# A change to a kernel

A Trainium2 kernel in Tile for eight cores. Each change is traced through the code before it is run; then its result is given, and at the end why.

## The inputs

From the reference program:

~~~python
kernel_name = 'mk_pixart_resid_d2_seqx_r8_27b010'
~~~

The reference program's inputs, by name, type and shape, before any split over the cores:

~~~text
x: bfloat16 [16, 128, 128]
ctx_1024: bfloat16 [16, 128, 128]
condB_tau: bfloat16 [16]
fside_BxS2_0: bfloat16 [16, 128]
L0_xcond_Wq: bfloat16 [128, 128]
L0_xcond_bq: bfloat16 [128]
L0_xcond_Wk: bfloat16 [128, 128]
L0_xcond_bk: bfloat16 [128]
L0_xcond_Wv: bfloat16 [128, 128]
L0_xcond_bv: bfloat16 [128]
L0_xcond_Wo: bfloat16 [128, 128]
L0_xcond_bo: bfloat16 [128]
L0_ffn_Wg: bfloat16 [128, 8]
L0_ffn_W1: bfloat16 [8, 128, 512]
L0_ffn_b1: bfloat16 [8, 512]
L0_ffn_W2: bfloat16 [8, 512, 128]
L0_ffn_b2: bfloat16 [8, 128]
L1_xcond_Wq: bfloat16 [128, 128]
L1_xcond_bq: bfloat16 [128]
L1_xcond_Wk: bfloat16 [128, 128]
L1_xcond_bk: bfloat16 [128]
L1_xcond_Wv: bfloat16 [128, 128]
L1_xcond_bv: bfloat16 [128]
L1_xcond_Wo: bfloat16 [128, 128]
L1_xcond_bo: bfloat16 [128]
L1_ffn_Wg: bfloat16 [128, 8]
L1_ffn_bg: bfloat16 [8]
L1_ffn_W1: bfloat16 [8, 128, 512]
L1_ffn_b1: bfloat16 [8, 512]
L1_ffn_W2: bfloat16 [8, 512, 128]
L1_ffn_b2: bfloat16 [8, 128]
~~~

## The kernel

This version passes the check below.

~~~python
import numpy as np
import ml_dtypes
import concourse.bass as bass
import concourse.tile as tile
from concourse import mybir
from concourse.replica_groups import get_cc_xor_peer_info
BF = mybir.dt.bfloat16
F32 = mybir.dt.float32
I32 = mybir.dt.int32
ACT = mybir.ActivationFunctionType
ALU = mybir.AluOpType
AX = mybir.AxisListType
B8 = ("core_a", "core_b", "hbm")
E = 8
SQ8 = 1.0 / float(np.sqrt(8.0))
def input_shard_spec():
    return {
        "x": (B8, None, None),
        "ctx_1024": (B8, None, None),
        "condB_tau": (B8,),
        "fside_BxS2_0": (B8, None),
    }
class Bank:
    def __init__(self, kind, shape, dt, name):
        self.kind, self.shape, self.dt, self.name = kind, shape, dt, name
        self.left, self.slot, self.end, self._t = 0, None, 0.0, None
    def __getitem__(self, i):
        return self._t[i]
class Op:
    def __init__(self, eng, dur, fn, deps, banks, bonus):
        self.eng, self.dur, self.fn, self.deps, self.banks, self.bonus = eng, dur, fn, deps, banks, bonus
        self.users, self.level, self.start, self.end, self.alts = [], 0.0, None, None, []
class Order:
    OUT = {"pe": 190.0, "act": 150.0, "dve": 140.0, "pool": 160.0, "dma": 0.0}
    SAME = {"pe": 0.0, "act": 130.0, "dve": 120.0, "pool": 60.0}
    def __init__(self, kinds, name="b"):
        self.name = name
        self.ops, self.last, self.readers, self.kinds = [], {}, {}, kinds
        self.n, self.given = 0, set()
        self.bonus = None
    def bank(self, kind, shape, dt=F32):
        self.n += 1
        return Bank(kind, shape, dt, f"{self.name}{kind}{self.n}")
    def ready(self, key, t):
        o = Op("dma", 0.0, None, [], [], 0.0)
        o.start = o.end = t
        self.last.setdefault(key, []).append(o)
    def op(self, eng, dur, fn, r=(), w=(), banks=(), alts=()):
        deps = []
        for k in list(r) + list(w):
            deps += self.last.get(k, [])
        for k in w:
            deps += self.readers.get(k, [])
        o = Op(eng, dur, fn, list(dict.fromkeys(deps)), list(banks), self.bonus)
        o.alts = list(alts)
        for d in o.deps:
            d.users.append(o)
        for k in r:
            assert k in self.last or k in self.given, k
            self.readers.setdefault(k, []).append(o)
        for k in w:
            self.last.setdefault(k, []).append(o)
            self.readers[k] = []
        for b in banks:
            b.left += 1
        self.ops.append(o)
        return o
    def order(self):
        seen, stack = set(), [(o, False) for o in self.ops]
        while stack:
            o, back = stack.pop()
            if back:
                o.lead = o.bonus if o.bonus is not None else max([u.lead for u in o.users], default=0.0)
                o.level = o.dur + max([u.level + (self.SAME[o.eng] if u.eng == o.eng else self.OUT[o.eng]) for u in o.users], default=0.0)
            elif id(o) not in seen:
                seen.add(id(o))
                stack.append((o, True))
                stack += [(u, False) for u in o.users if id(u) not in seen]
        for o in self.ops:
            o.level += o.lead
        free = {"pe": 0.0, "act": 1500.0, "dve": 800.0, "pool": 5500.0}
        slots = {k: [0.0] * n for k, n in self.kinds.items()}
        todo, done = list(self.ops), []
        while todo:
            cand = []
            for o in todo:
                if any(d.end is None for d in o.deps):
                    continue
                bank_t = 0.0
                for b in o.banks:
                    if b.slot is None:
                        bank_t = max(bank_t, min([s for s in slots[b.kind] if s is not None], default=1e18))
                if bank_t >= 1e18:
                    continue
                pickd = None
                for eng, dur, fn in [(o.eng, o.dur, o.fn)] + o.alts:
                    t = max(free[eng], bank_t)
                    if eng == "pe" and t < 5000.0:
                        dur *= 1.7
                    for d in o.deps:
                        t = max(t, d.end + (self.SAME[eng] if d.eng == eng else self.OUT[d.eng]))
                    if pickd is None or t + dur < pickd[0] + pickd[2]:
                        pickd = (t, eng, dur, fn)
                cand.append((pickd, o))
            assert cand, "no instruction can be ordered"
            first = min(cand, key=lambda c: c[0][0])
            near = [c for c in cand if c[0][1] == first[0][1] and c[0][0] <= first[0][0] + 20.0]
            (t, eng, dur, fn), o = max(near, key=lambda c: c[1].level)
            for b in o.banks:
                if b.slot is None:
                    b.slot = min((s, i) for i, s in enumerate(slots[b.kind]) if s is not None)[1]
                    slots[b.kind][b.slot] = None
            o.eng, o.dur, o.fn, o.start, o.end = eng, dur, fn, t, t + dur
            free[eng] = o.end
            for b in o.banks:
                b.left -= 1
                b.end = max(b.end, o.end + self.OUT[eng])
                if b.left == 0:
                    slots[b.kind][b.slot] = b.end
            todo.remove(o)
            done.append(o)
        return done
    def as_recorded(self):
        free = {k: list(range(n)) for k, n in self.kinds.items()}
        for o in self.ops:
            for b in o.banks:
                if b.slot is None:
                    b.slot = free[b.kind].pop(0)
                b.left -= 1
                if b.left == 0:
                    free[b.kind].append(b.slot)
        return self.ops
    def keep_busy(self, done, fn, start, share):
        res, end = [], start
        for o in done:
            if o.eng == "pe":
                stop = end + (o.start - 40.0 - end) * share
                while True:
                    dur = 107.0 if end < 5000.0 else 56.0
                    if end + dur > stop:
                        break
                    f = Op("pe", dur, fn, [], [], 0.0)
                    f.start, f.end = end, end + dur
                    res.append(f)
                    end += dur
                end = max(end, o.end)
            res.append(o)
        return res
def mmc(n):
    return max(25.0, 0.495 * n + 2.5)
def dps(n, ptr=0):
    return (62 + n) * 1.04 + 60 * ptr
def dsb(n, ptr=0):
    return (66 + n) * 1.04 + 60 * ptr
def aps(n, ptr=0):
    return (61 + n) * 0.833 + 93 * ptr
def asb(n, ptr=0):
    return (112 + n) * 0.833 + 93 * ptr
def kernel(tc, ins, outs):
    nc = tc.nc
    out = outs[0]
    pe, dve, act, pool, sp = nc.tensor, nc.vector, nc.scalar, nc.gpsimd, nc.sync
    tab = np.zeros((128, 132), np.float32)
    tab[:, 0:128] = np.eye(128)
    for p in range(128):
        tab[p, 128 + (p % 32) // 8] = 1.0
    tab_d = nc.inline_tensor(tab.astype(ml_dtypes.bfloat16), name="tab")
    KINDS = {"h": 4, "m": 3}
    BASE = {"h": 0, "m": 4, "fill": 7}
    S = Order(KINDS)
    with (
        tc.sbuf_pool(name="w", bufs=1) as wp,
        tc.psum_pool(name="ps", bufs=1) as ps,
        nc.allow_non_contiguous_dma(reason="small bias and per-key tables"),
    ):
        cnt = [0]
        kept, replay, scratch, mark = {}, {}, [], [False]
        def T(shape, dt=BF):
            key = (tuple(shape), dt)
            if key in replay and replay[key]:
                return replay[key].pop(0)
            cnt[0] += 1
            t = wp.tile(shape, dt, name=f"t{cnt[0]}")
            kept.setdefault(key, []).append(t)
            if mark[0]:
                scratch.append(t)
            return t
        hw_t, sw_t, q_t, hw_done = [190.0], [1500.0], [0.0], []
        def load(eng, key, out_, in_, nbytes):
            eng.dma_start(out=out_, in_=in_)
            x = max(7.0, nbytes / 340.0)
            if eng is pool:
                issue = sw_t[0]
                sw_t[0] += 520.0
            else:
                issue = hw_t[0]
                if len(hw_done) >= 8:
                    issue = max(issue, hw_done[-8])
                hw_t[0] = issue + 364.0
            st = max(issue + 1000.0, q_t[0])
            q_t[0] = st + x
            if eng is not pool:
                hw_done.append(st + x + 900.0)
            S.ready(key, st + x + 900.0)
        act.preload_act_table_set("natural_log_exp_and_others")
        KB = 1024
        x0, ctx, tabt = T([128, 2, 128]), T([128, 2, 128]), T([128, 132])
        ident = tabt[:, 0:128]
        WN = ("k", "q", "v", "o")
        wraw = [T([128, 4, 128]) for l in range(2)]
        tau, dlt, rows, dltb = T([128, 2]), T([128, 2]), T([1, 6, 128]), T([128, 2, 128])
        w1, wb, w2, wgr, wgb, b2 = {}, {}, {}, {}, {}, {}
        for l in range(2):
            w1[l], wb[l], w2[l] = T([128, E, 512]), T([128, E, 512]), T([128, E, 4, 128])
            wgr[l], wgb[l], b2[l] = T([128, E]), T([128, E]), T([E, 128])
            dve.memset(wgb[l][96:128], 0.0)
            dve.memset(wgr[l][96:128], 0.0)
        load(sp, "x0", x0[:], ins["x"].rearrange("b s d -> s b d"), 64 * KB)
        load(act, "ctx", ctx[:], ins["ctx_1024"].rearrange("b s d -> s b d"), 64 * KB)
        load(sp, "tab", tabt[:], tab_d[:], 33 * KB)
        load(act, "wr0k", wraw[0][:, 0, :], ins["L0_xcond_Wk"][:], 32 * KB)
        load(sp, "tau", tau[:], ins["condB_tau"][:].unsqueeze(0).to_broadcast([128, 2]), 4 * KB)
        load(act, "wr0q", wraw[0][:, 1, :], ins["L0_xcond_Wq"][:], 32 * KB)
        load(sp, "wr0v", wraw[0][:, 2, :], ins["L0_xcond_Wv"][:], 32 * KB)
        load(sp, "dlt", dlt[:], ins["fside_BxS2_0"].rearrange("b s -> s b"), 30 * KB)
        for i, n in enumerate(("bq", "bv", "bo")):
            load(pool, f"{n}0", rows[:, i, :], ins[f"L0_xcond_{n}"][:].unsqueeze(0), 256)
        load(sp, "wr0o", wraw[0][:, 3, :], ins["L0_xcond_Wo"][:], 32 * KB)
        for l in range(2):
            load(sp, f"b1{l}", w1[l][127:128], ins[f"L{l}_ffn_b1"][:].unsqueeze(0), 8 * KB)
            load(sp, f"wgr{l}", wgr[l][0:127, :], ins[f"L{l}_ffn_Wg"][0:127, :], 2 * KB)
            load(sp, f"wgb{l}", wgb[l][0:127, :], ins[f"L{l}_ffn_Wg"][127:128, :].to_broadcast([127, E]), 2 * KB)
            if l == 1:
                load(sp, "wgr1", wgr[1][127:128, :], ins["L1_ffn_bg"][:].unsqueeze(0), 16)
            if l == 1:
                load(sp, "dltb", dltb[:], ins["fside_BxS2_0"].rearrange("b s -> (b s)").unsqueeze(0).to_broadcast([128, 256]).rearrange("p (b s) -> p b s", b=2), 64 * KB)
            load(pool if l == 0 else sp, f"b2{l}", b2[l][:], ins[f"L{l}_ffn_b2"][:], 2 * KB)
            for h in range(2):
                es = slice(4 * h, 4 * h + 4)
                load(sp, f"w1{l}{h}", w1[l][0:127, es, :], ins[f"L{l}_ffn_W1"][es, 0:127].rearrange("e d f -> d e f"), 508 * KB)
                load(sp, f"wb{l}{h}", wb[l][0:127, es, :], ins[f"L{l}_ffn_W1"][es, 127:128, :].rearrange("e d f -> d e f").to_broadcast([127, 4, 512]), 508 * KB)
                load(sp, f"w2{l}{h}", w2[l][:, es], ins[f"L{l}_ffn_W2"][es].rearrange("e (p c) d -> p e c d", c=4), 512 * KB)
            if l == 0:
                for i, n in enumerate(WN):
                    load(sp, f"wr1{n}", wraw[1][:, i, :], ins[f"L1_xcond_W{n}"][:], 32 * KB)
                for i, n in enumerate(("bq", "bv", "bo")):
                    load(sp, f"{n}1", rows[:, 3 + i, :], ins[f"L1_xcond_{n}"][:].unsqueeze(0), 256)
        ones = T([1, 128])
        epst = T([128, 1], F32)
        dve.memset(ones[:], 1.0)
        dve.memset(epst[:], 1e-5)
        xnm = {}
        for l in range(2):
            for t in range(2):
                xnm[l, t] = T([128, 128])
                dve.memset(xnm[l, t][:, 127:128], 1.0)
        dltb_s, exact_bufs = None, None
        def evac(dst, src, n, half, **k):
            S.op("dve", dps(n // 2 if half else n), lambda: dve.tensor_copy(dst, src()), alts=[("act", aps(n), lambda: act.copy(dst, src()))], **k)
        exps = []
        def layernorm(tag, xk, xt, xn, w):
            st, mv, lv, rs, xnT = T([128, 6], F32), T([128, 2], F32), T([128, 1], F32), T([128, 1], F32), T([128, 128])
            S.op("dve", 202, lambda: dve.bn_stats(st[:], xt), r=xk, w=[tag + "st"])
            S.op("dve", 75, lambda: dve.bn_aggr(mv[:], st[:]), r=[tag + "st"], w=[tag + "mv"])
            exps.append(S.op("act", 188, lambda: act.activation(lv[:], mv[:, 1:2], ACT.Ln, bias=epst[:]), r=[tag + "mv"], w=[tag + "lv"]))
            exps.append(S.op("act", 94, lambda: act.activation(rs[:], lv[:], ACT.Exp, scale=-0.5), r=[tag + "lv"], w=[tag + "rs"]))
            S.op("dve", 256, lambda: dve.tensor_scalar(xn[:, 0:w], xt[:, 0:w], mv[:, 0:1], rs[:], ALU.subtract, ALU.mult), r=xk + [tag + "rs"], w=[tag + "xn"])
            p = S.bank("m", [128, 128], BF)
            S.op("pe", mmc(128), lambda: pe.transpose(p[:], xn[:], ident), r=[tag + "xn", "tab"], w=[tag + "p"], banks=[p])
            evac(xnT[:], lambda: p[:], 128, 1, r=[tag + "p"], w=[tag + "xnT"], banks=[p])
            return tag + "xnT", xnT
        tau_s, mtau, ed = T([128, 2], F32), T([128, 2, 4], F32), T([128, 2], F32)
        S.op("dve", 70, lambda: dve.tensor_scalar(tau_s[:], tau[:], SQ8, None, ALU.mult), r=["tau"], w=["tau_s"])
        for b in range(2):
            S.op("dve", 131, lambda b=b: dve.tensor_scalar(mtau[:, b, :], tabt[:, 128:132], tau_s[:, b : b + 1], None, ALU.mult), r=["tau_s", "tab"], w=[f"mtau{b}"])
        exps.append(S.op("act", 95, lambda: act.activation(ed[:], dlt[:], ACT.Exp, scale=SQ8), r=["dlt"], w=["ed"]))
        NOK = 66
        okt, edlo, edhi = T([128, NOK]), T([128, 2], F32), T([128, 2], F32)
        S.op("pool", 70, lambda: pool.tensor_scalar(edlo[:], ed[:], 1e-13, None, ALU.is_ge), r=["ed"], w=["edlo"])
        S.op("pool", 70, lambda: pool.tensor_scalar(edhi[:], ed[:], 1e13, None, ALU.is_le), r=["ed"], w=["edhi"])
        S.op("pool", 100, lambda: pool.tensor_tensor(okt[:, 64:66], edlo[:], edhi[:], ALU.mult), r=["edlo", "edhi"], w=["okt"])
        ctxT = T([128, 256])
        p_ctx = S.bank("m", [128, 256], BF)
        for b in range(2):
            S.op("pe", mmc(128), lambda b=b: pe.transpose(p_ctx[:, 128 * b : 128 * b + 128], ctx[:, b, :], ident), r=["ctx", "tab"], w=["ctxp"], banks=[p_ctx])
        evac(ctxT[:], lambda: p_ctx[:], 256, 1, r=["ctxp"], w=["ctxT"], banks=[p_ctx])
        wT = [T([128, 4, 128]) for l in range(2)]
        kz = T([128, 2, 2, 4, 128])
        vA = T([128, 2, 2, 16, 9])
        for l in range(2):
            S.op("dve", 100, lambda l=l: dve.tensor_copy(vA[:, l, :, :, 8], ed[:].unsqueeze(2).to_broadcast([128, 2, 16])), r=["ed"], w=[f"va{l}o"])
        def attn_weights(l):
            S.bonus = None
            for i, n in enumerate(WN):
                p = S.bank("m", [128, 128], BF)
                S.op("pe", mmc(128), lambda p=p, i=i: pe.transpose(p[:], wraw[l][:, i, :], ident), r=[f"wr{l}{n}", "tab"], w=[f"wtp{l}{n}"], banks=[p])
                evac(wT[l][:, i, :], lambda p=p: p[:], 128, 1, r=[f"wtp{l}{n}"], w=[f"wt{l}{n}"], banks=[p])
        def keys_values(l, exact=False):
            for b in range(2):
                p = S.bank("m", [128, 128])
                if not exact:
                    S.op("pe", mmc(128), lambda p=p, b=b: pe.matmul(p[:], wT[l][:, 0, :], ctxT[:, 128 * b : 128 * b + 128], start=True, stop=True), r=[f"wt{l}k", "ctxT"], w=[f"kp{l}{b}"], banks=[p])
                    S.op("dve", 602, lambda p=p, b=b: dve.tensor_tensor(kz[:, l, b], p[:].unsqueeze(1).to_broadcast([128, 4, 128]), mtau[:, b, :].unsqueeze(2).to_broadcast([128, 4, 128]), ALU.mult), r=[f"kp{l}{b}", f"mtau{b}"], w=[f"kz{l}{b}"], banks=[p])
                pv = S.bank("m", [128, 128])
                def vmm(pv=pv, b=b):
                    pe.matmul(pv[:], ones[:], rows[:, 3 * l + 1, :], start=True, stop=False)
                    pe.matmul(pv[:], ctxT[:, 128 * b : 128 * b + 128], wT[l][:, 2, :], start=False, stop=True)
                S.op("pe", 2 * mmc(128), vmm, r=[f"wt{l}v", "ctxT", f"bv{l}"], w=[f"vp{l}{b}"], banks=[pv])
                if exact:
                    S.op("act", 251, lambda pv=pv, b=b: act.copy(vA[:, l, b, :, 0:8], pv[:].rearrange("k (h e) -> k h e", e=8)), r=[f"vp{l}{b}"], w=[f"va{l}{b}"], banks=[pv])
                    continue
                S.op("act", 251, lambda pv=pv, b=b: act.activation(vA[:, l, b, :, 0:8], pv[:].rearrange("k (h e) -> k h e", e=8), ACT.Copy, scale=ed[:, b : b + 1]), r=[f"vp{l}{b}", "ed"], w=[f"va{l}{b}"], banks=[pv])
        LEAD = 2500.0
        def attention(l, b, xk, xin, xout, xok, exact=False):
            tag, mark[0] = f"a{l}{b}", True
            S.bonus = LEAD * (1 - b)
            xn = T([128, 128])
            nk, xnT = layernorm(tag, xk, xin, xn, 128)
            q = S.bank("m", [128, 128])
            S.op("pe", mmc(128), lambda: pe.matmul(q[:], rows[:, 3 * l, :], ones[:], start=True, stop=False), r=[f"bq{l}"], w=[tag + "q0"], banks=[q])
            S.op("pe", mmc(128), lambda: pe.matmul(q[:], wT[l][:, 1, :], xnT[:], start=False, stop=True), r=[f"wt{l}q", nk, tag + "q0"], w=[tag + "q"], banks=[q])
            qT, pT = T([128, 128]), T([128, 4, 4, 128])
            evac(qT[:], lambda: q[:], 128, 0, r=[tag + "q"], w=[tag + "qT"], banks=[q])
            scs = [S.bank("h", [128, 4, 128]) for g in range(4)]
            o = S.bank("m", [128, 16, 9])
            def score(gs):
                for j in range(4):
                    for g in gs:
                        r = slice(32 * g, 32 * g + 32)
                        kk = kz[r, l, b, j, :]
                        pe.matmul(scs[g][:, j, :], qT[r, :] if exact else kk, kk if exact else qT[r, :], start=True, stop=True, skip_group_check=True)
            for gs in ((0, 1), (2, 3)):
                S.op("pe", 8 * 58, lambda gs=gs: score(gs), r=[tag + "qT", f"kz{l}{b}"], w=[f"{tag}s{g}" for g in gs], banks=[scs[g] for g in gs])
            for g in range(4):
                if exact:
                    raw, cen, mx, ex = exact_bufs[g % 2]
                    S.op("dve", 600, lambda g=g, raw=raw: dve.tensor_tensor(raw[:], scs[g][:], dltb_s[:, b : b + 1, :].to_broadcast([128, 4, 128]), ALU.add), r=[f"{tag}s{g}", "dltb_s"], w=[f"{tag}raw{g}"], banks=[scs[g]])
                    S.op("dve", 600, lambda raw=raw, mx=mx: dve.reduce_max(mx[:], raw[:], axis=AX.X), r=[f"{tag}raw{g}"], w=[f"{tag}mx{g}"])
                    S.op("dve", 600, lambda raw=raw, cen=cen, mx=mx: dve.tensor_tensor(cen[:], raw[:], mx[:].unsqueeze(2).to_broadcast([128, 4, 128]), ALU.subtract), r=[f"{tag}raw{g}", f"{tag}mx{g}"], w=[f"{tag}cen{g}"])
                    exps.append(S.op("act", 478, lambda cen=cen, ex=ex: act.activation(ex[:], cen[:], ACT.Exp), r=[f"{tag}cen{g}"], w=[f"{tag}ex{g}"]))
                    tp = S.bank("m", [128, 4, 128], BF)
                    def flip(tp=tp, ex=ex):
                        for j in range(4):
                            pe.transpose(tp[:, j, :], ex[:, j, :], ident)
                    S.op("pe", 4 * 66, flip, r=[f"{tag}ex{g}"], w=[f"{tag}tp{g}"], banks=[tp])
                    S.op("act", 478, lambda g=g, tp=tp: act.copy(pT[:, g], tp[:]), r=[f"{tag}tp{g}"], w=[f"{tag}p{g}"], banks=[tp])
                else:
                    exps.append(S.op("act", 478, lambda g=g: act.activation(pT[:, g], scs[g][:], ACT.Exp), r=[f"{tag}s{g}"], w=[f"{tag}p{g}"], banks=[scs[g]]))
            for g in range(4):
                def pv(g=g):
                    for j in range(4):
                        h = 4 * g + j
                        pe.matmul(o[:, h, :], pT[:, g, j, :], vA[:, l, b, h, :], start=True, stop=True, skip_group_check=True)
                S.op("pe", 4 * 35, pv, r=[f"{tag}p{g}", f"va{l}{b}", f"va{l}o"], w=[tag + "o"], banks=[o])
            rd, ao, aoT = T([128, 16, 1], F32), T([128, 16, 8]), T([128, 128])
            S.op("dve", 165, lambda: dve.reciprocal(rd[:], o[:, :, 8:9]), r=[tag + "o"], w=[tag + "rd"], banks=[o])
            if not exact:
                lo, hi, at = T([128, 16], F32), T([128, 16], F32), 16 * (2 * l + b)
                S.op("pool", 70, lambda: pool.tensor_scalar(lo[:], rd[:, :, 0], 1e-30, None, ALU.is_ge), r=[tag + "rd"], w=[tag + "lo"])
                S.op("pool", 70, lambda: pool.tensor_scalar(hi[:], rd[:, :, 0], 1e15, None, ALU.is_le), r=[tag + "rd"], w=[tag + "hi"])
                S.op("pool", 100, lambda: pool.tensor_tensor(okt[:, at : at + 16], lo[:], hi[:], ALU.mult), r=[tag + "lo", tag + "hi"], w=["okt"])
            S.op("dve", 202, lambda: dve.tensor_tensor(ao[:], o[:, :, 0:8], rd[:].to_broadcast([128, 16, 8]), ALU.mult), r=[tag + "o", tag + "rd"], w=[tag + "ao"], banks=[o])
            p = S.bank("m", [128, 128], BF)
            S.op("pe", mmc(128), lambda: pe.transpose(p[:], ao[:].rearrange("q h e -> q (h e)"), ident), r=[tag + "ao"], w=[tag + "aop"], banks=[p])
            evac(aoT[:], lambda: p[:], 128, 1, r=[tag + "aop"], w=[tag + "aoT"], banks=[p])
            r = S.bank("m", [128, 128])
            S.op("pe", mmc(128), lambda: pe.matmul(r[:], ones[:], rows[:, 3 * l + 2, :], start=True, stop=False), r=[f"bo{l}", tag + "ao"], w=[tag + "r0"], banks=[r])
            S.op("pe", mmc(128), lambda: pe.matmul(r[:], aoT[:], wT[l][:, 3, :], start=False, stop=True), r=[tag + "aoT", f"wt{l}o", tag + "r0"], w=[tag + "r"], banks=[r])
            S.op("dve", 202, lambda: dve.tensor_tensor(xout, r[:], xin, ALU.add), r=[tag + "r"] + xk, w=[xok], banks=[r])
            mark[0] = False
        wg = {}
        def expert_weights(l):
            S.bonus = None
            for e in range(E):
                def sub(eng, e=e):
                    eng.tensor_tensor(w1[l][0:127, e], w1[l][0:127, e], wb[l][0:127, e], ALU.subtract)
                S.op("pool", 1050, lambda f=sub: f(pool), r=[f"w1{l}{e // 4}", f"wb{l}{e // 4}"], w=[f"we{l}{e}"], alts=[("dve", dsb(256), lambda f=sub: f(dve))] if l == 0 else [])
            wgf = T([128, E], F32)
            wg[l] = T([128, 2, E])
            S.op("pool", 155, lambda: pool.tensor_tensor(wgf[:], wgr[l][:], wgb[l][:], ALU.subtract), r=[f"wgr{l}", f"wgb{l}"], w=[f"wgf{l}"])
            S.op("pool", 130, lambda: pool.tensor_copy(wg[l][:, 0, :], wgf[:]), r=[f"wgf{l}"], w=[f"wgh{l}"])
            S.op("pool", 155, lambda: pool.tensor_tensor(wg[l][:, 1, :], wgf[:], wg[l][:, 0, :], ALU.subtract), r=[f"wgf{l}", f"wgh{l}"], w=[f"wg{l}"])
        def moe(l, t, xk, xin, xout, xok):
            tag, mark[0] = f"m{l}{t}", True
            S.bonus = LEAD * (1 - t)
            nk, xnT = layernorm(tag, xk, xin, xnm[l, t], 127)
            lg = S.bank("m", [128, E])
            def router():
                pe.matmul(lg[:], xnT[:], wg[l][:, 0, :], start=True, stop=False)
                pe.matmul(lg[:], xnT[:], wg[l][:, 1, :], start=False, stop=True)
            S.op("pe", 50, router, r=[nk, f"wg{l}"], w=[tag + "lg"], banks=[lg])
            top, sm, z, u, g0, gat = T([128, 8], F32), T([128, 1], F32), T([128, E], F32), T([128, E], F32), T([128, E], F32), T([128, E], F32)
            gb, gT = T([128, E]), T([E, 128])
            S.op("dve", 73, lambda: dve.max(top[:], lg[:]), r=[tag + "lg"], w=[tag + "top"], banks=[lg])
            S.op("dve", 69, lambda: dve.tensor_tensor(sm[:], top[:, 0:1], top[:, 1:2], ALU.add), r=[tag + "top"], w=[tag + "sm"])
            S.op("dve", 133, lambda: dve.tensor_scalar(z[:], lg[:], top[:, 1:2], None, ALU.max), r=[tag + "top", tag + "lg"], w=[tag + "z"], banks=[lg])
            if l == 0:
                exps.append(S.op("act", 193, lambda: act.activation(u[:], z[:], ACT.Exp, scale=-2.0, bias=sm[:]), r=[tag + "z", tag + "sm"], w=[tag + "u"]))
                u1 = T([128, E], F32)
                S.op("dve", 73, lambda: dve.tensor_scalar(u1[:], u[:], 1.0, 1e30, ALU.add, ALU.min), r=[tag + "u"], w=[tag + "u1"])
                S.op("dve", 119, lambda: dve.reciprocal(g0[:], u1[:]), r=[tag + "u1"], w=[tag + "g0"])
            else:
                sm2 = T([128, 1], F32)
                S.op("dve", 69, lambda: dve.tensor_scalar(sm2[:], sm[:], -0.5, None, ALU.mult), r=[tag + "sm"], w=[tag + "sm2"])
                S.op("act", 193, lambda: act.activation(u[:], z[:], ACT.Tanh, bias=sm2[:]), r=[tag + "z", tag + "sm2", "gelu"], w=[tag + "u"])
                S.op("dve", 73, lambda: dve.tensor_scalar(g0[:], u[:], 0.5, 0.5, ALU.mult, ALU.add), r=[tag + "u"], w=[tag + "g0"])
            S.op("dve", 138, lambda: dve.scalar_tensor_tensor(gat[:], lg[:], top[:, 1:2], g0[:], ALU.is_ge, ALU.mult), r=[tag + "lg", tag + "top", tag + "g0"], w=[tag + "gat"], banks=[lg])
            w1v = w1[l][:].rearrange("d e (p c) -> d e c p", c=4)
            prev = [xk, xin]
            for e in range(E):
                h = S.bank("h", [128, 4, 128])
                hT = T([128, 4, 128])
                he, ye = f"{tag}h{e}", f"{tag}y{e}"
                def up(h=h, e=e):
                    for c in range(4):
                        pe.matmul(h[:, c, :], w1v[:, e, c, :], xnT[:], start=True, stop=True, skip_group_check=True)
                S.op("pe", 4 * mmc(128), up, r=[nk, f"we{l}{e}", f"b1{l}"], w=[he], banks=[h])
                if l == 1:
                    S.op("act", 478, lambda h=h, hT=hT: act.activation(hT[:], h[:], ACT.Gelu), r=[he, "gelu"], w=[he + "T"], banks=[h])
                else:
                    S.op("act", 478, lambda h=h, hT=hT: act.activation(hT[:], h[:], ACT.Relu), r=[he], w=[he + "T"], banks=[h], alts=[("dve", 598, lambda h=h, hT=hT: dve.tensor_scalar(hT[:], h[:], 0.0, None, ALU.max))])
                y = S.bank("m", [128, 128])
                def down(y=y, hT=hT, e=e):
                    for c in range(4):
                        pe.matmul(y[:], hT[:, c, :], w2[l][:, e, c, :], start=(c == 0), stop=(c == 3), skip_group_check=True)
                S.op("pe", 4 * mmc(128), down, r=[he + "T", f"w2{l}{e // 4}"], w=[ye], banks=[y])
                last = e == E - 1
                acc = None if last else T([128, 128], F32)
                dst = xout if last else acc[:]
                S.op("dve", 263, lambda dst=dst, y=y, e=e, pv=prev[1]: dve.scalar_tensor_tensor(dst, y[:], gat[:, e : e + 1], pv, ALU.mult, ALU.add), r=prev[0] + [ye, tag + "gat"], w=[xok if last else ye + "a"], banks=[y])
                prev = [[ye + "a"], dst]
                if e == 3:
                    S.op("dve", 73, lambda: dve.tensor_copy(gb[:], gat[:]), r=[tag + "gat"], w=[tag + "gb"])
                    gp = S.bank("m", [E, 128], BF)
                    S.op("pe", 30, lambda: pe.transpose(gp[:], gb[:], ident), r=[tag + "gb"], w=[tag + "gp"], banks=[gp])
                    evac(gT[:], lambda: gp[:], 128, 1, r=[tag + "gp"], w=[tag + "gT"], banks=[gp])
                    bp = S.bank("m", [128, 128])
                    S.op("pe", mmc(128), lambda: pe.matmul(bp[:], gT[:], b2[l][:], start=True, stop=True), r=[tag + "gT", f"b2{l}"], w=[tag + "bp"], banks=[bp])
                    nx = T([128, 128], F32)
                    S.op("dve", 202, lambda nx=nx, pv=prev[1]: dve.tensor_tensor(nx[:], bp[:], pv, ALU.add), r=prev[0] + [tag + "bp"], w=[tag + "nx"], banks=[bp])
                    prev = [[tag + "nx"], nx[:]]
            mark[0] = False
        x1, x2, x3 = [[T([128, 128], F32) for t in range(2)] for i in (1, 2, 3)]
        x4 = [T([128, 128]) for t in range(2)]
        onesc, cnts, bad = T([128, 1]), T([1, 1], F32), T([1, 1], I32)
        dve.memset(onesc[:], 1.0)
        flag = []
        def network(exact):
            del exps[:]
            if not exact:
                attn_weights(0)
            keys_values(0, exact)
            for t in range(2):
                attention(0, t, ["x0"], x0[:, t, :], x1[t][:], f"x1{t}", exact)
            if not exact:
                expert_weights(0)
            for t in range(2):
                moe(0, t, [f"x1{t}"], x1[t][:], x2[t][:], f"x2{t}")
            if not exact:
                attn_weights(1)
            keys_values(1, exact)
            if not exact:
                expert_weights(1)
            for t in range(2):
                attention(1, t, [f"x2{t}"], x2[t][:], x3[t][:], f"x3{t}", exact)
            S.ready("gelu", 0.0)
            S.bonus = None
            pre = S.op("act", 1283, lambda: act.preload_act_table_set("gelu_and_others"), w=["gelu"])
            if not exact:
                S.bonus = 1e5
                p = S.bank("m", [1, NOK])
                S.op("pe", 50, lambda: pe.matmul(p[:], onesc[:], okt[:], start=True, stop=True), r=["okt"], w=["okp"], banks=[p])
                S.op("dve", 130, lambda: dve.reduce_sum(cnts[:], p[:], axis=AX.X), r=["okp"], w=["cnts"], banks=[p])
                S.op("dve", 70, lambda: dve.tensor_scalar(bad[:], cnts[:], -1.0, float(128 * NOK), ALU.mult, ALU.add), r=["cnts"], w=["bad"])
                S.bonus = 1e6
                S.op("pe", 1400, lambda: flag.append(nc.values_load(bad[:], min_val=0, max_val=128 * NOK)), r=["bad"], w=["flag"])
                S.bonus = None
            for t in range(2):
                moe(1, t, [f"x3{t}"], x3[t][:], x4[t][:], f"x4{t}")
            for o_ in exps:
                pre.deps.append(o_)
                o_.users.append(pre)
        def emit(order):
            for o_ in order:
                for b in o_.banks:
                    if b._t is None:
                        b._t = ps.tile(b.shape, b.dt, name=b.name, offset=2048 * (BASE[b.kind] + b.slot))
                o_.fn()
        network(False)
        every = [T([128, 8, 128]) for t in range(2)]
        for t in range(2):
            pool.memset(every[t][:], 0.0)
        zero = T([128, 128])
        dve.memset(zero[:], 0.0)
        fill_t = ps.tile([128, 512], F32, name="fill", offset=2048 * BASE["fill"])
        def fill():
            pe.matmul(fill_t[:, 0:128], zero[:], zero[:], start=True, stop=True)
        with tc.manual_schedule():
            emit(S.keep_busy(S.order(), fill, 500.0, 1.0))
        with tc.If(flag[0] > 0):
            S = Order(KINDS, "f")
            S.given = {"x0", "tab", "ctxT", "dltb", *(f"{k}{l}" for l in range(2) for k in ("bq", "bv", "bo", "wg", "b1", "b2")), *(f"wt{l}{n}" for l in range(2) for n in WN), *(f"we{l}{e}" for l in range(2) for e in range(E)), *(f"w2{l}{h}" for l in range(2) for h in range(2)), *(f"kz{l}{b}" for l in range(2) for b in range(2))}
            for key, ts in kept.items():
                replay[key] = [t_ for t_ in ts if t_ in scratch]
            dltb_s = T([128, 2, 128], F32)
            exact_bufs = [(T([128, 4, 128], F32), T([128, 4, 128], F32), T([128, 4], F32), T([128, 4, 128])) for i in range(2)]
            S.op("dve", 300, lambda: dve.tensor_scalar(dltb_s[:], dltb[:], SQ8, None, ALU.mult), r=["dltb"], w=["dltb_s"])
            for l in range(2):
                S.op("dve", 100, lambda l=l: dve.memset(vA[:, l, :, :, 8], 1.0), w=[f"va{l}o"])
            act.preload_act_table_set("natural_log_exp_and_others")
            network(True)
            emit(S.as_recorded())
        with tc.collective(replica_groups=[list(range(8))], shared_outs=[e_[:] for e_ in every], sems=2) as cc:
            for arm in tc.SwitchCoreId([mybir.EngineType.Pool]):
                rank = arm.logical % 8
                route = [get_cc_xor_peer_info(arm.logical - rank + r, r, node_id_4=arm.node_id_4) for r in range(8)]
                if rank:
                    to = route[rank]
                    for t in range(2):
                        cc.remote_dma(every[t][:, rank, :], x4[t][:], remote_sem=cc.sems[t], pid=to.peer_pid, routing_id=to.peer_routing_id, dma_engine_mask=to.peer_dma_mask)
                else:
                    cc.wait_entry_barrier(synchronizes=[e_[:] for e_ in every])
                    for t in range(2):
                        n = sum(bin(route[r].peer_dma_mask).count("1") for r in range(1, 8))
                        cc.wait_inc(cc.sems[t], n, acquire=[every[t][:]])
        o_v = out.rearrange("(r b) s d -> b s r d", r=8)
        for t in range(2):
            act.dma_start(out=o_v[t][:, 0, :], in_=x4[t][:])
            sp.dma_start(out=o_v[t][:, 1:8, :], in_=every[t][:, 1:8, :])
~~~

## The check

Each version is built for the chip and then run in the instruction-level simulator with its race detector on. The run must end, and the outputs must be finite and agree with the reference within bounds. A version can fail by a data race, a semaphore race, a deadlock, NaN or inf, wrong values, a read of memory that it has not written, or a refusal by the build. The simulator fills memory that was never written with NaN and refuses most reads of bytes that still belong to an earlier tile. Tile gives a tile its slot at its first write; tiles of one tag take their slots in the order in which the code first writes them, while other ready work may be reordered; a deadlock over slots is found when the kernel is built.

## Change 1, to the kernel above

~~~diff
--- before.py
+++ after.py
@@ -171,6 +171,7 @@
     with (
         tc.sbuf_pool(name="w", bufs=1) as wp,
         tc.psum_pool(name="ps", bufs=1) as ps,
+        tc.tile_pool(name="dr", bufs=1, space=bass.MemoryType.DRAM) as dp,
         nc.allow_non_contiguous_dma(reason="small bias and per-key tables"),
     ):
         cnt = [0]
@@ -441,7 +442,7 @@
                     prev = [[tag + "nx"], nx[:]]
             mark[0] = False
         x1, x2, x3 = [[T([128, 128], F32) for t in range(2)] for i in (1, 2, 3)]
-        x4 = [T([128, 128]) for t in range(2)]
+        x4 = T([128, 2, 128])
         onesc, cnts, bad = T([128, 1]), T([1, 1], F32), T([1, 1], I32)
         dve.memset(onesc[:], 1.0)
         flag = []
@@ -476,7 +477,7 @@
                 S.op("pe", 1400, lambda: flag.append(nc.values_load(bad[:], min_val=0, max_val=128 * NOK)), r=["bad"], w=["flag"])
                 S.bonus = None
             for t in range(2):
-                moe(1, t, [f"x3{t}"], x3[t][:], x4[t][:], f"x4{t}")
+                moe(1, t, [f"x3{t}"], x3[t][:], x4[:, t, :], f"x4{t}")
             for o_ in exps:
                 pre.deps.append(o_)
                 o_.users.append(pre)
@@ -487,9 +488,7 @@
                         b._t = ps.tile(b.shape, b.dt, name=b.name, offset=2048 * (BASE[b.kind] + b.slot))
                 o_.fn()
         network(False)
-        every = [T([128, 8, 128]) for t in range(2)]
-        for t in range(2):
-            pool.memset(every[t][:], 0.0)
+        every = dp.tile([16, 128, 128], BF, name="every", addr_space="Local")
         zero = T([128, 128])
         dve.memset(zero[:], 0.0)
         fill_t = ps.tile([128, 512], F32, name="fill", offset=2048 * BASE["fill"])
@@ -510,20 +509,15 @@
             act.preload_act_table_set("natural_log_exp_and_others")
             network(True)
             emit(S.as_recorded())
-        with tc.collective(replica_groups=[list(range(8))], shared_outs=[e_[:] for e_ in every], sems=2) as cc:
+        with tc.collective(replica_groups=[list(range(8))], shared_outs=[every[:]], sems=1) as cc:
             for arm in tc.SwitchCoreId([mybir.EngineType.Pool]):
                 rank = arm.logical % 8
                 route = [get_cc_xor_peer_info(arm.logical - rank + r, r, node_id_4=arm.node_id_4) for r in range(8)]
                 if rank:
                     to = route[rank]
-                    for t in range(2):
-                        cc.remote_dma(every[t][:, rank, :], x4[t][:], remote_sem=cc.sems[t], pid=to.peer_pid, routing_id=to.peer_routing_id, dma_engine_mask=to.peer_dma_mask)
+                    cc.remote_dma(every[2 * rank : 2 * rank + 2].rearrange("b s d -> s b d"), x4[:], remote_sem=cc.sems[0], pid=to.peer_pid, routing_id=to.peer_routing_id, dma_engine_mask=to.peer_dma_mask)
                 else:
-                    cc.wait_entry_barrier(synchronizes=[e_[:] for e_ in every])
-                    for t in range(2):
-                        n = sum(bin(route[r].peer_dma_mask).count("1") for r in range(1, 8))
-                        cc.wait_inc(cc.sems[t], n, acquire=[every[t][:]])
-        o_v = out.rearrange("(r b) s d -> b s r d", r=8)
-        for t in range(2):
-            act.dma_start(out=o_v[t][:, 0, :], in_=x4[t][:])
-            sp.dma_start(out=o_v[t][:, 1:8, :], in_=every[t][:, 1:8, :])
+                    cc.wait_entry_barrier(synchronizes=[every[:]])
+                    cc.wait_inc(cc.sems[0], sum(bin(route[r].peer_dma_mask).count("1") for r in range(1, 8)), acquire=[every[:]])
+        act.dma_start(out=out[0:2].rearrange("b s d -> s b d"), in_=x4[:])
+        sp.dma_start(out=out[2:16], in_=every[2:16])
~~~

### Trace

1. Diff, hunk by hunk.
 - `dp`: a new DRAM pool, bufs=1.
 - `x4`: from two bf16 [128,128] tiles to one [128,2,128] tile. Layer 1's `moe` writes `x4[:, t, :]`.
 - `every`: from two SBUF tiles [128,8,128] to one DRAM tile [16,128,128] bf16. The two lines `for t in range(2): pool.memset(every[t][:], 0.0)` are removed.
 - Collective: `shared_outs=[every[:]]`, `sems=1`. One `remote_dma` per sender into `every[2*rank : 2*rank+2]`, one `wait_inc`.
 - Output: `act` stores `out[0:2]` from `x4`, `sp` stores `out[2:16]` from `every[2:16]`. Both are now outside any loop.

2. Who writes `x4`? In `moe(1, t, ...)` the last expert has `dst = xout if last else acc[:]`, so at e=7 the DVE `scalar_tensor_tensor` writes `x4[:, 0, :]` for t=0 and `x4[:, 1, :]` for t=1. Each is 128 partitions by 128 bf16, 256 bytes. Together they fill the 512 bytes per partition. The operand `xout` is an access pattern in both versions, and its offset of 128 elements, 256 bytes, is aligned for bf16. The order keys `x40` and `x41` are unchanged. Every byte of `x4` is written before the collective.

3. Does the new shape of `x4` disturb the reuse in `T`? The key becomes ((128,2,128), BF), which `x0`, `ctx` and `dltb` also use. In the branch, `replay[key] = [t_ for t_ in ts if t_ in scratch]`. A tile enters `scratch` only while `mark[0]` is true; `x4` is made after `moe` and `attention` have been defined but before either is called, so the mark is False. The replay list for that key holds none of these tiles. The branch's `dltb_s` is F32, another key. The suspicion closes.

4. Space: SBUF loses two tiles of 2048 bytes per partition and gains nothing; `x4` keeps 512 bytes in total. DRAM gains 16·128·128·2 = 524288 bytes. PSUM banks are untouched: h 0–3, m 4–6, fill 7.

5. Remote transfer, shapes. Sender rank 1: destination `every[2:4]`, shape [2,128,128], rearranged to [128,2,128]; source `x4[:]`, [128,2,128]. Rank 4 writes `every[8:10]`; rank 7 writes `every[14:16]`. The seven destinations are disjoint and cover 2..15. The innermost run is 128 bf16, 256 bytes, contiguous on both sides. The DRAM view may permute its leading axes, because partitions matter only for the SBUF side, whose dim 0 is the partition. A DMA may write HBM, no cast occurs, so the operand looks legal.

6. Do the semaphore counts still match? Before: `cc.sems[0]` and `cc.sems[1]` each received one transfer from each of 7 peers, and each wait used the sum of `bin(route[r].peer_dma_mask).count("1")` over r=1..7. Now one transfer per peer goes to `cc.sems[0]`, and the wait uses the same sum. If every sender's mask has m set bits, the target is 7m and the supply is 7m. No increment is left over and none is missing. A partial count cannot be mistaken for the full one, because the wait needs the total of all seven. No other waiter uses this semaphore.

7. Does rank 0 read before the data has landed? `cc.wait_inc(..., acquire=[every[:]])` names the whole tile, and the `sp` store that follows reads `every[2:16]`. The Trainium skill says that the strongly ordered semaphore increment lands only after every earlier write from its DMA engine, so the full total means that the data has landed. On rank 0 the store reads ranks 1..7 complete. `out[2*r+b]` receives `every[2*r+b]`, which agrees with the old `"(r b) s d -> b s r d"`: for r=4, b=1 both name row 9. Own rows: `out[0:2]` viewed as s, b, d takes `x4`. No value is misplaced on rank 0.

8. Entry barrier: `cc.wait_entry_barrier(synchronizes=[every[:]])` remains for rank 0. `shared_outs` and the collective's entry barrier, which each sender's `remote_dma` waits for, formerly kept remote writes behind the memset; now no local write precedes them, so there is no race from that side.

9. The removed memset. What did it supply? The waits and remote writes sit inside the arm on `rank`, but the two final stores stand after the collective and are issued by all eight cores. On rank 0, `every[2:16]` is filled by peers. On rank 3, who writes its own `every[2:16]`? `cc.remote_dma(every[2 * rank : 2 * rank + 2]..., pid=to.peer_pid, ...)` writes a peer's copy. The XOR route pairs rank r with r ^ r = 0, so every sender targets rank 0. Nobody targets ranks 1 to 7.

10. Before, the line `pool.memset(every[t][:], 0.0)` ran on all cores, so ranks 1..7 copied zeros. Now is there another local write of `every`? The names that touch it are `dp.tile`, `shared_outs`, `remote_dma`, `wait_entry_barrier`, `wait_inc` and the `sp` store. Declaring a shared output moves no data in any printed line, and the acquire belongs to rank 0's arm. On ranks 1..7, 14·128·128 elements, 458752 bytes, are read with no writer.

11. Could that be harmless? The other cores' rows 2..15 of `out` were zeros in the passing version, so a comparison with the full reference can rest only on rank 0, and finite rubbish there might not matter. But the check names a read of memory never written as a failure of its own, and unwritten memory is filled with NaN, so the copy on rank 1 reads NaN for its `out[2:16]`. Whether the simulator examines a DRAM source of a plain DMA as strictly as an SBUF source is not shown by the printed code; this is the one route by which the version could pass.

12. Remaining places: `fill` and `zero` are unchanged; the `act` store waits for `x4` through tile dependencies, and `remote_dma` also only reads `x4`, so the two readers do not conflict. The Trainium skill's warning on DMA transposes beside remote writes does not apply, as no DMA transpose is issued.

13. Weighing: shapes, counts and order on rank 0 all close. The certain defect is that seven of eight cores execute `sp.dma_start(out=out[2:16], in_=every[2:16])` on bytes without any writer once the memset is gone. This happens on every schedule. The forecast is a refused read of unwritten memory, with NaN in the outputs of ranks 1..7 as the next form, and a pass only if the unwritten DRAM read is tolerated on the cores that are not compared.

Verdict before the run: it reads memory that it has not written, or goes out of bounds (chance of passing: 42 in 100).

### Result

The version produced NaN or inf.

~~~text
concourse.bass_interp.WorkerFailure: Worker process crashed during simulation: 2 (exit code 1)
Worker 2 raised bass_rust.NonfiniteError: every_379 has 229376 nan elements, 100%
~~~

## Trying a fix

Steps 9 to 11 found this: worker 2's final store reads `every[2:16]`, 14·128·128 = 229376 elements, all NaN in `every_379`, because the memset went without a replacement. The repair must fill the DRAM tile on every core before the collective; DMA can do that from a zeroed SBUF tile.

~~~diff
--- before.py
+++ after.py
@@ -490,4 +490,7 @@
         network(False)
         every = dp.tile([16, 128, 128], BF, name="every", addr_space="Local")
+        blank = T([128, 16, 128])
+        pool.memset(blank[:], 0.0)
+        sp.dma_start(out=every[:].rearrange("b s d -> s b d"), in_=blank[:])
         zero = T([128, 128])
         dve.memset(zero[:], 0.0)
~~~

Every core now writes all 16 rows of `every` with zeros before the shared output is announced, so ranks 1 to 7 store finite zeros. `blank` takes 4096 bytes per partition, what the two removed SBUF tiles took. The new risk is rank 0: its local fill must finish before peers write, which `shared_outs` and the entry barrier should order for a DMA as they did for the memset. A pass is likely. Chance of passing: 85 in 100.

The patched version passed the check.

The run confirms that a local fill of `every` on all cores removes the NaN, and that rank 0 accepts it before the peers' writes; it was not run on a chip. It cures the fault and gives up the saved memset and its 4096 SBUF bytes per partition. "must fill the DRAM tile on every core" is too strong: peers fill rows 2 to 15 on rank 0, and no store reads rows 0 and 1.

## Why change 1 failed

The rule that decides comes from the check's text: memory never written holds NaN. The run shows that this applies to a DRAM source of a DMA.

In the first kernel `pool.memset(every[t][:], 0.0)` gave those bytes their value on all eight cores, and `shared_outs=[e_[:] for e_ in every]` with the collective's entry barrier, which each sender's `remote_dma` waits for, kept the peers' writes on rank 0 behind it.

On a chip those rows would hold leftover bytes, and ranks 1 to 7 would copy them into `out[2:16]` in place of the zeros.

The trace in hindsight. The forecast had the right cause but not the form: it put a refused read of unwritten memory first, and the run ended with NaN, which step 13 named second. Steps 9 and 10 decided it.

Step 11's open doubt, whether a DRAM source is examined, is settled: it is. Step 6 assumed the increments per transfer from unprinted code; the patched version keeps those lines and passed. No second fault showed.

To carry over. When a change removes the clearing of a buffer that peers fill on only one core, check every later read that all cores execute, and find a local writer for those bytes on the cores that receive nothing, or keep those cores from reading them.
